# A change to a kernel

A Trainium2 kernel in raw Bass. Each change is traced through the code before it is run; then its result is given, and at the end why.

## The inputs

From the reference program:

~~~python
kernel_name = 'mk_adaln_d1_jaxref_r4_8db7de'
~~~

The reference program's inputs, by name, type and shape:

~~~text
L0_attn_in_features: float32 [8, 512, 256]
L0_attn_q_proj_weight: float32 [256, 256]
L0_attn_k_proj_weight: float32 [256, 256]
L0_attn_v_proj_weight: float32 [256, 256]
L0_attn_o_proj_weight: float32 [256, 256]
L0_ffn_ln_g: float32 [256]
L0_ffn_ln_b: float32 [256]
L0_ffn_wq: float32 [256, 256]
L0_ffn_wk: float32 [256, 256]
L0_ffn_wv: float32 [256, 256]
L0_ffn_wo: float32 [256, 256]
L0_ffn_gate_w: float32 [8, 256]
L0_ffn_w1: float32 [8, 256, 1024]
L0_ffn_b1: float32 [8, 1024]
L0_ffn_w2: float32 [8, 1024, 256]
L0_ffn_b2: float32 [8, 256]
L0_c: float32 [8, 256]
L0_wmod: float32 [256, 1536]
~~~

## The kernel

This version passes the check below. Parts that the changes do not touch are left out, as marked.

~~~python
from contextlib import ExitStack
import numpy as np
import concourse.bass as bass
from concourse import mybir
F32 = mybir.dt.float32
BF16 = mybir.dt.bfloat16
I32 = mybir.dt.int32
ALU = mybir.AluOpType
ACT = mybir.ActivationFunctionType
AX_X = mybir.AxisListType.X
P = 128
# ... lines 12 to 18 stand in the diff
WIDTH = (16, 8)
CAUSAL = (True, False)
M_PARTS = 3
SLICES = 8
# ... lines 23 to 25 left out
BLANK_SLICES = ((3, 7), (6, 7))
TILES = 2
TILE_ROWS = 64
PASSES = (2, 1)
MAX_ROW = 61
ONES_DMAS = 18
UNIT_HEADS = 8
GROUP = 4
BATCHES = 8
LOOPS = BATCHES - 2
UNITS = ((0, 1), (2, 3, 4, 5))
T_STEPS = 4
VALUES_SLOT = (3, 1)
ROWS_AFTER = 2
NORMALISE_AFTER = 3
TURN_SLOT = 1
LN_PIECES = 5 + ROOT_STEPS
def head_at(k):
    return k // 2 + k % 2 * (GROUP // 2)
def tile_rows(k):
    first = head_at(k) * TILES // GROUP * TILE_ROWS
    return slice(first, first + TILE_ROWS)
# ... lines 48 to 54 stand in the diff
def attention(main, lead, beside, handed=(), hand_on=None):
    out, waiting = [], {}
    for at, item in handed:
        waiting.setdefault(at, []).append(item)
    count = max(len(main), len(lead))
    early = set()
    for p in range(count):
        for half in (range(2), range(2, SLOTS)):
# ... lines 63 to 71 left out
            for k in half:
                for item in beside.pop(p * SLOTS + k, []):
                    if item[0] == "maxima_early":
                        if p + 1 < len(lead):
                            early.add(item[1])
                            out.append(("maxima", *lead[p + 1], item[1]))
                    elif item[0] == "values_early":
                        early.add("values")
# ... lines 80 to 89 stand in the diff
                waiting.setdefault((p + NORMALISE_AFTER, TURN_SLOT), []).append(("normalise", off, a, s // T_STEPS))
        if p < len(lead) and lead[p][2] % GROUP == GROUP - 1:
            waiting.setdefault((p + ROWS_AFTER, TURN_SLOT), []).append(("max_rows", lead[p][0], lead[p][1], lead[p][2] // GROUP))
    for p, k in sorted(waiting):
        if hand_on is None:
            out += waiting[p, k]
        else:
            hand_on += [((p - count, k), (i[0], i[1] - 1, *i[2:])) for i in waiting[p, k]]
    for slot in sorted(beside):
        assert slot >= count * SLOTS
        out += [item for item in beside[slot] if not item[0].endswith("_early")]
    return out
# ... lines 102 to 110 stand in the diff
    return [("layernorm", off, n, piece) for piece in range(LN_PIECES)]
def place_layernorm(plan, at, off, n, together=1):
    for piece, item in enumerate(layernorm_items(off, n)):
        place(plan, at + piece // together, [item])
# ... lines 115 to 131 stand in the diff
        for n in range(2, 4):
            items += [*in_pieces("expert_in", off, j, n), ("gelu", off, j, n)]
# ... lines 134 to 167 stand in the diff
    before += attention([], steps_of_attention(0, 1)[:LEAD], {}, hand_on=first)
    first = sorted((at, (i[0], i[1] + 1, *i[2:])) for at, i in first)
# ... lines 170 to 195 stand in the diff
    left = []
    loop = attention(steps_of_attention(0, 1) + steps_of_attention(2, 0), ahead, beside, first, left)
# ... lines 198 to 214 stand in the diff
    place_experts(beside, 0, n1 + 15)
    place(beside, n1 + 48, [("load_gate", 1), ("load_expert_in", 1, 0), ("load_expert_out", 1, 0)])
    place(beside, n1 + 56, [("bias_part", 1, 0), ("bias_columns", 1)])
    place_experts(beside, 1, 2 * n1 + 3)
    ahead = steps_of_attention(0, 1)[LEAD:] + steps_of_attention(1, 1)
    after = attention(steps_of_attention(0, 1) + steps_of_attention(1, 1), ahead, beside, first)
    after = [item for item in after if item != ("keep_x", 2)]
# ... lines 222 to 235 left out
BANKS = ("scores0", "scores1", "scores2", "max0", "max1", "max2", "out", "side")
# ... lines 237 to 239 left out
    for name, items in plan:
        count = dict.fromkeys(BANKS, 0)
        unfinished = set()
        assert len(set(items)) == len(items)
        for item in items:
# ... lines 245 to 259 left out
        for bank in BANKS:
            begun[bank] += turns * count[bank]
    return fills, per_loop
def build(nc, x, wq1, wk1, wv1, wo1, ln_g, ln_b, wq2, wk2, wv2, wo2, w1, b1, w2, b2, c, wmod, out):
    _, S, D = x.shape
    E, _, F = w1.shape
    T = S // P
    C = D // P
    FT = F // P
    EXP_TOK = S // 2
    assert S == 512 and D == 256 and T == 4 and C == 2 and EXP_TOK == 256
    plan = sections()
    fills, per_loop = number_fills(plan)
    q_dram = [nc.dram_tensor("q_parts0", (2, SLICES, D, S), BF16, kind="Internal").ap(),
              nc.dram_tensor("q_parts1", (2, C, SLICES, P, S), BF16, kind="Internal").ap()]
    k_dram = [nc.dram_tensor("k_parts0", (2, SLICES, D, S), BF16, kind="Internal").ap(),
              nc.dram_tensor("k_parts1", (2, C, SLICES, P, S), BF16, kind="Internal").ap()]
    mod_dram = nc.dram_tensor("mod_rows", (BATCHES, 4 * D), F32, kind="Internal").ap()
    with ExitStack() as ctx:
        def sb(name, shape, dt=F32):
            return ctx.enter_context(nc.sbuf_tensor(name, shape, dt))
# ... lines 281 to 284 left out
        region = {b: psum("bank_" + b, [P, 512])[:, :] for b in BANKS}
        outb, side = region["out"], region["side"]
        ident = sb("ident", [P, P])
        causal = sb("causal", [P, S])
# ... lines 289 to 293 left out
        w_qkv = [[sb("w%s%d" % (n, a), [P, C, D]) for n in "qkv"] for a in range(2)]
        w_o = [sb("wo%d" % a, [P, C, D]) for a in range(2)]
# ... lines 296 to 298 left out
        x_in = sb("x_in", [P, T, D])
        x_again = sb("x_again", [P, T, D])
        x1 = sb("x1", [P, T, D])
        x_res = sb("x_res", [P, T, D])
        normed = [sb("normed%d" % n, [P, T, D]) for n in range(2)]
        ffn_x = normed[1]
        ffn_xT_next = sb("ffn_xT_next", [P, C, S])
        ffn_xT = sb("ffn_xT", [P, C, S])
        act_T = sb("act_T", [P, C, S])
        parts = [sb("parts%s" % n, [P, 3, C, S], BF16) for n in "qk"]
        rest = sb("rest", [P, 2, S])
# ... lines 310 to 316 left out
        heads_T = sb("heads_T", [P, C, S])
# ... lines 318 to 320 left out
        mod_bc = sb("mod_bc", [P, 3, D])
# ... lines 322 to 330 left out
        mean_var = sb("mean_var", [P, 3, T, 2])
        rstd = sb("rstd", [P, 3, T])
# ... lines 333 to 338 stand in the diff
        gate_tmp = hidden_T[0:BATCHES, 4:8, :].rearrange("b (k i) d -> b k i d", k=2)
        def stage(tile, at, shape):
            n = shape[0] * shape[1]
            flat_tile = tile[:, :, :].rearrange("p a s -> p (a s)")[:, at:at + n]
# ... lines 343 to 348 left out
        filled = {b: sem("filled_" + b) for b in BANKS}
        drained = {b: sem("drained_" + b) for b in BANKS}
# ... lines 351 to 373 left out
        rstd_made = [sem("rstd_made%d" % n) for n in range(3)]
        normed_made = [sem("normed_made%d" % n) for n in range(3)]
        top_made = [sem("top_made%d" % a) for a in range(2)]
        second_made = [sem("second_made%d" % a) for a in range(2)]
        split_made = [sem("split_made%d" % a) for a in range(2)]
# ... lines 379 to 385 left out
        x1_made = sem("x1_made")
# ... lines 387 to 395 left out
        def number(fill):
            return fill[1]
        def wait(eng, semaphore, value):
            if value > 0:
                eng.wait_ge(semaphore, value)
        def filled_by(name, item):
            return fills[name, item] if (name, item) in fills else fills[name, (*item, 0)]
        def walk(eng, share, in_pieces=False, start=False):
            for name, items in plan:
                if (name == "start") != start:
                    continue
                if not in_pieces:
                    items = [i[:-1] if i[0] in PIECES else i for i in items
                             if i[0] not in PIECES or i[-1] == PIECES[i[0]] - 1]
                for turn in range(LOOPS if name == "loop" else 1):
                    for item in items:
                        if item[0] in share:
                            fs = [(bank, turn * per_loop[bank] + n) for bank, n in filled_by(name, item)]
                            share[item[0]](item[1] + turn + (LOOPS if name == "after" else 0), fs, *item[2:])
# ... lines 415 to 443 left out
        def _(sp):
            for j in range(2):
                sp.sem_inc(y_stored[j], 1)
            sp.sem_inc(y_made, 1)
            def load_x(b, f):
# ... lines 449 to 455 stand in the diff
                sp.dma_start(mod_bc[:, :, :].rearrange("p v d -> p (v d)"),
                             mod_dram[b, 0:3 * D].partition_broadcast(P)).then_inc(mod_loaded, 16)
            def load_gate(b, f):
                wait(sp, y_made, 2 * b + 1)
                sp.dma_start(gb_bc[:, :], mod_dram[b, 3 * D:4 * D].partition_broadcast(P)).then_inc(gate_loaded, 16)
# ... lines 461 to 463 left out
            def expert_in(b, f, j, n):
                hidden_fill[0] = f[0]
            def load_expert_in(b, f, j):
# ... lines 467 to 469 left out
                else:
                    bank, _ = hidden_fill[0]
                    wait(sp, filled[bank], number(hidden_fill[0]) + 1)
                sp.dma_start(w_in[:, :, :], w1[e].rearrange("(c p) n -> p c n", p=P)).then_inc(w_in_loaded, 16)
            def load_expert_out(b, f, j):
# ... lines 475 to 483 stand in the diff
                for at, (part, n, again) in zip(FIRST_SLICES[a], (Q_COPIES, K_COPIES)[t], strict=True):
                    src = parts[t][:, part:part + 1, oc, :].broadcast_to([P, n, S]) if again else parts[t][:, part:part + n, oc, :]
                    sp.dma_start(dst[:, at:at + n, :], src).then_inc(parts_stored[a], 16)
            def stacks(b, f, u):
                a = 0 if u in UNITS[0] else 1
                d = WIDTH[a]
                buf = buffer_of(u, b)
                wait(sp, parts_stored[a], 16 * copies * (b + 1))
                wait(sp, *buffer_free(u, b))
                at = u % 2 * UNIT_HEADS
# ... lines 494 to 559 left out
        def _(pool):
# ... lines 561 to 567 left out
                               pattern=[[-1, P]], channel_multiplier=1).then_inc(const_made, 1)
            pool.affine_select(out=causal[:, S - P:S], in_=causal[:, S - P:S], compare_op=ALU.is_ge, fill=MASKED,
# ... lines 570 to 586 stand in the diff
                n = 4 * groups * b + 4 * g
                buf = g % 2
                wait(pool, drained["side"], number(f[0]) + 1)
# ... lines 590 to 592 left out
                else:
                    other, count = previous(a, b)
# ... lines 595 to 604 left out
            def scores(b, f, a, s, k):
                if not CAUSAL[a] or k < GROUP - 1:
                    return
                bank, _ = f[0]
# ... lines 609 to 613 left out
            def ffn_input(b, f, half):
                for t in range(2 * half, 2 * half + 2):
                    wait(pool, normed_made[1], T * b + t + 1)
                    pool.tensor_tensor(ffn_x[:, t, :], normed[1][:, t, :], mod_bc[:, 1, :], ALU.mult).then_inc(ffn_scaled, 1)
# ... lines 618 to 629 stand in the diff
                (bank, _), = f
                wait(pool, res_made, T * (b + 1))
                wait(pool, drained[bank], number(f[0]) + 1)
                pool.tensor_tensor(y_out[:, j, :, :], y_out[:, j, :, :], x_res[:, 2 * j:2 * j + 2, :], ALU.add)\
                    .then_inc(y_made, 1)
            def bias_part(b, f, piece):
# ... lines 636 to 666 stand in the diff
                    return
                (bank, _), = f
                wait(act, filled[bank], number(f[0]) + 1)
                if n == 1:
                    nc.scalar.activation(ffn_xT_next[:, cc, :], region[bank], ACT.Copy).then_inc(drained[bank], 1)
                else:
                    nc.scalar.activation(act_T[:, cc, :], region[bank], ACT.Identity, bias=lnb_T[:, cc:cc + 1],
                                         scale=lng_T[:, cc:cc + 1]).then_inc(drained[bank], 1)
            def scores(b, f, a, s, k):
                q0 = (s % T) * P if CAUSAL[a] else 0
                if k == 0:
                    if s >= 2:
                        wait(act, values_done[a], steps_of[a] * b + s - 1)
                    else:
                        other, count = previous(a, b)
                        wait(act, values_done[other], steps_of[other] * count - 1 + s)
                bank, _ = f[0]
# ... lines 684 to 692 stand in the diff
                groups = [h // GROUP for h in HEADS]
                if g >= 2:
                    wait(act, sums_inverted[a], groups[a] * b + g - 1)
                else:
                    other, count = previous(a, b)
                    wait(act, sums_inverted[other], groups[other] * count)
                nc.scalar.activation(out_raw[:, g % 2, :], outb[:, :], ACT.Copy).then_inc(drained["out"], 1)
            def head_features(b, f, a, cc):
                (bank, _), = f
                wait(act, filled[bank], number(f[0]) + 1)
                nc.scalar.activation(heads_T[:, cc, :], region[bank], ACT.Copy).then_inc(drained[bank], 1)
# ... lines 704 to 709 stand in the diff
                if n == 0:
# ... lines 711 to 713 left out
                for k in range(2):
                    ins = nc.scalar.activation(hidden_T[:, 2 * n + k, :], region[bank][:, k * 256:(k + 1) * 256],
                                               ACT.Gelu, bias=b1_cur[:, j, 2 * n + k:2 * n + k + 1])
                ins.then_inc(drained[bank], 1)
            def keep_v(b, f):
                wait(act, values_done[1], steps_of[1] * b)
                nc.scalar.activation(v_tile[1][:, :, :, 0:WIDTH[1]], v_next[:, :, :, :], ACT.Copy).then_inc(v_kept, 1)
            def ffn_sum(b, f, mc):
                sum_fill[0] = f[0]
            sum_fill = {}
            def keep_x(b, f):
                if sum_fill:
                    bank, _ = sum_fill[0]
# ... lines 727 to 734 stand in the diff
            for k in range(4):
                pe.matmul(outb[:, k * P:(k + 1) * P], zeros[:, :], zeros[:, :], start=True, stop=True)
            maxb = (region["max0"], region["max1"])
            pe.wait_ge(weights_in, 16 * 9)
            n = 0
            for i in range(4):
                for ic in range(C):
                    if n >= 2:
                        pe.wait_ge(pro_drained, n - 1)
                    for oc in range(C):
                        ins = pe.transpose(maxb[n % 2][:, oc * P:(oc + 1) * P], stage_w[i][:, oc, ic * P:(ic + 1) * P],
# ... lines 746 to 767 left out
            def start_fill(f):
                bank, _ = f
                wait(pe, drained[bank], number(f))
            def to_features(b, f, n, cc):
                (bank, _), = f
                start_fill(f[0])
                if n == 1:
                    wait(pe, ffn_x_made, T * (b + 1))
                    src = ffn_x
                else:
                    wait(pe, normed_made[n], T * (b + 1))
                    src = normed[n % 2]
                for t in range(T):
                    ins = pe.transpose(region[bank][:, t * P:(t + 1) * P], src[:, t, cc * P:(cc + 1) * P], ident[:, :])
                ins.then_inc(filled[bank], 1)
            def wait_drained(fs, into=None):
                for bank, n in {bank: (bank, n) for bank, n in sorted(fs)}.values():
                    if bank != into:
                        wait(pe, drained[bank], number((bank, n)) + 1)
            features_fill, scores_fill = {}, {}
# ... lines 788 to 815 stand in the diff
                u = unit_of(a, g * GROUP)
                buf = buffer_of(u, b)
                if g * GROUP % UNIT_HEADS == 0 and qt == 0 and k == 0:
                    wait(pe, stack_loaded[u], 16 * stack_dmas[u] * (b + 1))
                bank, _ = f[0]
# ... lines 821 to 861 left out
            def values(b, f, a, s):
                g, kt = s // T, s % T
                q0 = kt * P if CAUSAL[a] else 0
                if kt == 0:
                    start_fill(f[0])
                    if a == 1 and s == 0:
                        wait(pe, v_kept, b + 1)
                bank, _ = scores_fill[s % 2]
                wait(pe, drained[bank], number(scores_fill[s % 2]) + 1)
                if CAUSAL[a]:
                    wait(pe, masked_made, T * HEADS[a] // GROUP * b + s + 1)
                for k in range(GROUP):
                    ins = pe.matmul(outb[32 * k:32 * k + WIDTH[a] + 1, q0:S], v_tile[a][:, kt, g * GROUP + k, :],
                                    probs[s % 2][:, k, q0:S], start=(kt == 0), stop=(kt == T - 1),
                                    skip_group_check=True)
                ins.then_inc(values_done[a], 1)
# ... lines 878 to 889 left out
            def head_features(b, f, a, cc):
# ... lines 891 to 894 left out
                for t in range(T):
                    ins = pe.transpose(region[bank][:, t * P:(t + 1) * P], heads[:, t, cc * P:(cc + 1) * P], ident[:, :])
                ins.then_inc(filled[bank], 1)
                heads_fill[cc] = f[0]
            heads_fill = {}
            turned_fill = {}
# ... lines 901 to 916 stand in the diff
                    wait_drained(heads_fill.values(), bank)
                    start_fill(f[0])
                ins = pe.matmul(region[bank], w_o[1][:, cc, mc * P:(mc + 1) * P], heads_T[:, cc, :],
# ... lines 920 to 925 left out
            def expert_in(b, f, j, n, k):
# ... lines 927 to 941 left out
            def expert_out(b, f, j, k, part):
# ... lines 943 to 948 left out
                for ft in range(2 * part, 2 * part + 2):
                    ins = pe.matmul(region[bank][:, 0:D], hidden_T[:, ft, k * P:(k + 1) * P],
# ... lines 951 to 953 left out
            walk(pe, {"to_features": to_features_noted, "qk": qk, "v": v, "maxima": maxima,
                      "max_rows": max_rows, "scores": scores, "values": values, "normalise": normalise_noted,
                      "head_features": head_features, "attention_out": attention_out, "ffn_sum": ffn_sum,
                      "expert_in": expert_in, "expert_out": expert_out}, in_pieces=True)
        @block.vector
# ... lines 959 to 989 stand in the diff
                    for t in range(2 * piece, 2 * piece + 2):
                        v.bn_stats(stats[:, n, t, :], src[:, t, :]).then_inc(stats_made[n], 1)
                elif piece == 2:
# ... lines 993 to 1009 stand in the diff
                (bank, _), = f
                if cc == 0:
                    v.tensor_copy(mod_cur[:, :], mod_T[:, :, b:b + 1].rearrange("p k b -> p (k b)"))\
                        .then_inc(mod_cur_made, 1)
                wait(dve, filled[bank], number(f[0]) + 1)
                if cc == 0:
# ... lines 1016 to 1031 stand in the diff
                bank, _ = f[0]
                wait(dve, filled[bank], number(f[0]) + 1)
                at = head_at(k) * T + qt
                dst = neg_max[:, g % 2, at:at + 1]
# ... lines 1036 to 1051 left out
            def normalise(b, f, a, g):
# ... lines 1053 to 1057 left out
                v.reciprocal(inv, turned[:, :, :, d]).then_inc(sums_inverted[a], 1)
                wait(dve, sums_inverted[a], groups * b + g + 1)
# ... lines 1060 to 1074 stand in the diff
                for j in range(2):
                    v.tensor_copy(b1_cur[:, j, :], b1_T[:, (b * 2 + j) % E * FT:((b * 2 + j) % E + 1) * FT]).then_inc(b1_made, 1)
            def ffn_sum(b, f, mc):
# ... lines 1078 to 1081 left out
            def expert_out(b, f, j, k):
# ... lines 1083 to 1142 left out
def kernel(**inputs):
# ... lines 1144 to 1147 left out
    for name in _INS:
        a = np.ascontiguousarray(inputs[name])
        arrays[f"in_{name}_dram"] = a
        args.append(nc.dram_tensor(f"in_{name}_dram", a.shape, mybir.dt.from_np(a.dtype), kind="ExternalInput").ap())
# ... lines 1152 to 1157 left out
~~~

## The check

Each version is built for the chip and then run in the instruction-level simulator with its race detector on. The run must end, and the outputs must be finite and agree with the reference within bounds. A version can fail by a data race, a semaphore race, a deadlock, NaN or inf, wrong values, a read of memory that it has not written, or a refusal by the build. The simulator fills memory that was never written with NaN and refuses most reads of bytes that still belong to an earlier tile.

## Change 1, to the kernel above

~~~diff
--- before.py
+++ after.py
@@ -12,7 +12,8 @@
 LN_EPS = 1e-5
 GATE_MIN = 0.25
 NEWTON = 3
-ROOT_STEPS = 3 + 3 * NEWTON
+GUESS_STEPS = 3
+ROOT_STEPS = GUESS_STEPS + 1 + 4 * NEWTON
 MASKED = -1e30
 LEAD = 8
 HEADS = (16, 32)
@@ -48,7 +49,7 @@
 def column_of(a, g, i, k):
     per = GROUP // TILES
     return (g % (UNIT_HEADS // GROUP) * PASSES[a] + i) * per + head_at(k) % per
-PIECES = {"qk": 2, "v": 2, "attention_out": 2, "ffn_sum": 2, "expert_in": 2, "expert_out": 4}
+PIECES = {"ffn_sum": 2, "expert_in": 2, "expert_out": 4}
 SLOTS = GROUP
 def in_pieces(*item):
     return [(*item, part) for part in range(PIECES[item[0]])]
@@ -80,10 +81,16 @@
                         out.append(("values", *main[p]))
                     else:
                         out.append(item)
-        if p < len(main) and "values" in early:
-            early.discard("values")
-        elif p < len(main):
-            waiting.setdefault((p + 1, VALUES_SLOT[main[p][1]]), []).append(("values", *main[p]))
+        if p < len(main):
+            off, a, s = main[p]
+            at = (p + 1, VALUES_SLOT[a])
+            if "values" in early:
+                early.discard("values")
+            else:
+                waiting.setdefault(at, []).append(("values", *main[p]))
+            if s % T_STEPS == T_STEPS - 1:
+                half = p * 2 + 2 + VALUES_SLOT[a] // 2 + 1
+                waiting.setdefault((half // 2, half % 2 * 2 + 1), []).append(("sums_out", *main[p]))
         if p < len(main):
             off, a, s = main[p]
             if s % T_STEPS == T_STEPS - 1:
@@ -102,9 +109,9 @@
 def place(plan, at, items, every=1):
     for n, item in enumerate(items):
         plan.setdefault(at + n * every, []).append(item)
-def place_together(plan, ats, items):
+def place_at(plan, ats, items):
     for at, item in zip(ats, items, strict=True):
-        plan.setdefault(at, []).extend(in_pieces(*item))
+        plan.setdefault(at, []).extend(in_pieces(*item) if item[0] in PIECES else [item])
 def steps_of_attention(off, a):
     return [(off, a, s) for s in range(T_STEPS * HEADS[a] // GROUP)]
 def layernorm_items(off, n):
@@ -115,17 +122,18 @@
 def features_items(off, n):
     return [("to_features", off, n, c) for c in range(2)]
 def v_items(a, off):
-    return [("v", off, a, half) for half in range(2)]
+    return [("v", off, a, t) for t in range(T_STEPS)]
 def qk_items(a, off):
-    return [("qk", off, a, t, oc) for t in range(2) for oc in range(2)]
+    return [("qk", off, a, t, oc, half) for t in range(2) for oc in range(2) for half in range(2)]
 def out_items(off):
-    return [("attention_out", off, half) for half in range(2)]
+    return [("attention_out", off, t) for t in range(T_STEPS)]
 def place_experts(plan, off, at):
     place(plan, at, [("head_features", off, 1, 0), ("head_features", off, 1, 1)], SLOTS)
-    place_together(plan, (at + 2 * SLOTS, at + 3 * SLOTS), [("ffn_sum", off, 0), ("ffn_sum", off, 1)])
+    place_at(plan, (at + 2 * SLOTS, at + 3 * SLOTS), [("ffn_sum", off, 0), ("ffn_sum", off, 1)])
     place(plan, at + 3 * SLOTS, [("keep_x", off + 1)])
     for j, start in ((0, at + 4 * SLOTS), (1, at + 8 * SLOTS)):
         items = plan.setdefault(start, [])
+        items.append(("gelu_table", off, j))
         for n in range(2):
             items += [*in_pieces("expert_in", off, j, n), ("gelu", off, j, n)]
         items += [("values_early",), ("maxima_early", 0), ("maxima_early", 1)]
@@ -134,34 +142,32 @@
         items += [("maxima_early", 2), ("maxima_early", 3)]
         if j == 0:
             items.append(("load_expert_in", off, 1))
-        place_together(plan, (start + SLOTS, start + 2 * SLOTS), [("expert_out", off, j, k) for k in range(2)])
+        place_at(plan, (start + 2, start + 2 * SLOTS), [("expert_out", off, j, k) for k in range(2)])
         if j == 0:
             plan[start + 2 * SLOTS].append(("load_expert_out", off, 1))
 def sections():
     start = [("load_x", 0), *layernorm_items(0, 0)]
     before = [("load_mod", 0), *features_items(0, 0), ("load_x", 1)]
-    for item in v_items(0, 0) + qk_items(0, 0):
-        before += in_pieces(*item)
+    before += v_items(0, 0) + qk_items(0, 0)
     before += [("stacks", 0, 0), ("stacks", 0, 1), *layernorm_items(1, 0), *features_items(1, 0),
                ("load_residual", 0), ("load_gate", 0)]
     ahead = steps_of_attention(0, 0) + steps_of_attention(1, 0)
     before += attention([], ahead[:LEAD], {})
     beside = {}
-    place_together(beside, (1, 5, 9, 13), qk_items(0, 1))
+    place_at(beside, range(1, 17, 2), qk_items(0, 1))
     place(beside, 18, [("stacks", 1, 0)])
     place(beside, 36, [("stacks", 1, 1)])
-    for item in v_items(0, 1):
-        beside.setdefault(67, []).extend(in_pieces(*item))
+    place_at(beside, (67, 67, 69, 69), v_items(0, 1))
     place(beside, 76, [("head_features", 0, 0, 0), ("head_features", 0, 0, 1)])
-    place_together(beside, (78, 80), out_items(0))
+    place_at(beside, (78, 78, 80, 80), out_items(0))
     place(beside, 82, [("load_residual", 1)])
     place_layernorm(beside, 82, 0, 1, 4)
     place(beside, 87, [("ffn_input", 0, 0), ("ffn_input", 0, 1), ("load_mod", 1)])
     place(beside, 93, features_items(0, 1))
     place_layernorm(beside, 90, 0, 2, 4)
     place(beside, 96, features_items(0, 2))
-    place_together(beside, (98, 100), v_items(1, 0))
-    place_together(beside, (103, 106, 109, 112), qk_items(1, 0))
+    place_at(beside, (98, 98, 100, 100), v_items(1, 0))
+    place_at(beside, (103, 103, 106, 106, 109, 109, 111, 111), qk_items(1, 0))
     place(beside, 114, [("stacks", 0, 2), ("stacks", 0, 3), ("keep_v", 0), ("keep_x", 0)])
     first = []
     before += attention(steps_of_attention(0, 0) + steps_of_attention(1, 0), ahead[LEAD:], beside, hand_on=first)
@@ -170,26 +176,27 @@
     n1 = SLOTS * T_STEPS * HEADS[1] // GROUP
     beside = {}
     place(beside, 0, [("load_x", 2), ("load_expert_in", 0, 0), ("load_expert_out", 0, 0), ("stacks", 0, 4)])
-    place(beside, 2, [("bias_part", 0, 0), ("bias_columns", 0)])
-    place(beside, 11, [("head_features", 1, 0, 0), ("head_features", 1, 0, 1)], 4)
+    place(beside, 7, [("bias_part", 0, 0), ("bias_columns", 0)])
+    place_at(beside, (11, 13), [("head_features", 1, 0, 0), ("head_features", 1, 0, 1)])
     place_layernorm(beside, 12, 2, 0)
-    place_together(beside, (23, 27), out_items(1))
+    place_at(beside, (15, 17, 19, 23), out_items(1))
     place(beside, 28, [("load_residual", 2)])
-    place(beside, 31, features_items(2, 0), 4)
-    place_together(beside, (39, 43), v_items(0, 2))
+    place_at(beside, (29, 33), features_items(2, 0))
+    place_at(beside, range(35, 67, 4), qk_items(0, 2))
+    place_at(beside, range(67, 83, 4), v_items(0, 2))
     place(beside, 35, [("stacks", 0, 5)])
-    place_together(beside, (47, 51, 55, 59), qk_items(0, 2))
-    place(beside, 34, layernorm_items(1, 1), 2)
-    place(beside, 68, [("ffn_input", 1, 0), ("ffn_input", 1, 1), ("load_mod", 2)])
-    place(beside, 79, features_items(1, 1), 4)
-    place_layernorm(beside, 78, 1, 2)
-    place(beside, 71, [("stacks", 2, 0)])
-    place(beside, 97, features_items(1, 2), 2)
-    place_together(beside, (103, 107), v_items(1, 1))
+    place(beside, 26, layernorm_items(1, 1), 2)
+    place(beside, 60, [("ffn_input", 1, 0), ("ffn_input", 1, 1), ("load_mod", 2)])
+    place_at(beside, (77, 81), features_items(1, 1))
+    place_layernorm(beside, 70, 1, 2)
+    place(beside, 75, [("stacks", 2, 0)])
+    place_at(beside, (91, 93), features_items(1, 2))
+    place_at(beside, (95, 97, 99, 103), v_items(1, 1))
     place(beside, 103, [("stacks", 2, 1)])
-    place_together(beside, (111, 115, 119, 123), qk_items(1, 1))
-    place(beside, n1 + 7, [("stacks", 1, 2), ("keep_v", 1)])
-    place(beside, n1 + 35, [("stacks", 1, 3)])
+    place_at(beside, range(107, 139, 4), qk_items(1, 1))
+    place(beside, n1 + 7, [("keep_v", 1)])
+    place(beside, n1 + 18, [("stacks", 1, 2)])
+    place(beside, n1 + 36, [("stacks", 1, 3)])
     place_experts(beside, 0, n1 + 15)
     place(beside, n1 + 64, [("load_gate", 1)])
     ahead = steps_of_attention(0, 1)[LEAD:] + steps_of_attention(2, 0) + steps_of_attention(1, 1)[:LEAD]
@@ -198,17 +205,17 @@
     assert first == sorted(left)
     beside = {}
     place(beside, 0, [("stacks", 0, 4), ("load_expert_in", 0, 0), ("load_expert_out", 0, 0)])
-    place(beside, 2, [("bias_part", 0, 0), ("bias_columns", 0)])
-    place(beside, 11, [("head_features", 1, 0, 0), ("head_features", 1, 0, 1)], 4)
-    place_together(beside, (19, 23), out_items(1))
-    place_layernorm(beside, 26, 1, 1, 2)
-    place(beside, 35, [("ffn_input", 1, 0), ("ffn_input", 1, 1)])
-    place(beside, 43, features_items(1, 1), 4)
-    place_layernorm(beside, 42, 1, 2, 2)
+    place(beside, 7, [("bias_part", 0, 0), ("bias_columns", 0)])
+    place_at(beside, (11, 13), [("head_features", 1, 0, 0), ("head_features", 1, 0, 1)])
+    place_at(beside, (15, 17, 19, 23), out_items(1))
+    place_layernorm(beside, 24, 1, 1, 2)
+    place(beside, 34, [("ffn_input", 1, 0), ("ffn_input", 1, 1)])
+    place_layernorm(beside, 44, 1, 2, 2)
     place(beside, 35, [("stacks", 0, 5)])
-    place(beside, 53, features_items(1, 2), 2)
-    place_together(beside, (59, 63), v_items(1, 1))
-    place_together(beside, (67, 71, 75, 79), qk_items(1, 1))
+    place_at(beside, (55, 57), features_items(1, 2))
+    place_at(beside, (59, 61, 63, 65, 67, 71, 75, 77), qk_items(1, 1))
+    place_at(beside, (79, 81, 83, 87), v_items(1, 1))
+    place_at(beside, (91, 93), features_items(1, 1))
     for u, at in zip(UNITS[1], (88, 103, 135, 167), strict=True):
         place(beside, at, [("stacks", 1, u)])
     place(beside, n1 + 3, [("keep_v", 1)])
@@ -333,6 +340,7 @@
         root = sb("root", [P, 3, 2, T])
         c_T = sb("c_T", [P, C, BATCHES])
         silu = sb("silu", [P, 3, C, BATCHES])
+        spare = sb("spare", [P, 1])
         ones = y_out[0:P // SLICES, 0, :, :].rearrange("p t d -> p (t d)").bitcast(BF16)[:, 0:S]
         blank = x_res[:, :, :].rearrange("p t d -> p (t d)").bitcast(BF16).rearrange("p (i s) -> p i s", s=S)
         mod_row = hidden_T[0:BATCHES, 0:4, :]
@@ -449,7 +457,7 @@
                 wait(sp, normed_made[0], T * b)
                 sp.dma_start(x_in[:, :, :], x[b].rearrange("(t p) d -> p t d", p=P)).then_inc(x_loaded, 16)
             def load_residual(b, f):
-                wait(sp, x1_made, 2 * b)
+                wait(sp, x1_made, T * b)
                 sp.dma_start(x_again[:, :, :], x[b].rearrange("(t p) d -> p t d", p=P)).then_inc(residual_loaded, 16)
             def load_mod(b, f):
                 wait(sp, ffn_x_made, T * b)
@@ -475,9 +483,10 @@
                 e = (b * 2 + j) % E
                 wait(sp, y_made, 2 * b + j + 1)
                 sp.dma_start(w_out[:, :, :], w2[e].rearrange("(f p) n -> p f n", p=P)).then_inc(w_out_loaded, 16)
-            def qk(b, f, a, t, oc):
-                n = 2 * t + oc
-                wait(sp, split_made[a], 4 * b + n + 1)
+            def qk(b, f, a, t, oc, half):
+                if half == 0:
+                    return
+                wait(sp, split_made[a], 8 * b + 2 * (2 * t + oc) + 2)
                 dram = (q_dram, k_dram)[t][a][b % 2]
                 dst = dram[:, oc * P:(oc + 1) * P, :] if a == 0 else dram[oc]
                 dst = dst.rearrange("i p s -> p i s")
@@ -570,17 +579,18 @@
                                base=0, pattern=[[-1, P]], channel_multiplier=1).then_inc(const_made, 1)
             pool.memset(ones, 1.0).then_inc(ones_made, 1)
             pool.memset(blank, 0.0).then_inc(ones_made, 1)
-            def qk(b, f, a, t, oc):
-                n = 4 * b + 2 * t + oc
-                buf = (2 * t + oc) % 2
+            def qk(b, f, a, t, oc, half):
+                n = 8 * b + 2 * (2 * t + oc) + half
+                buf = oc % 2
+                cols = slice(half * (S // 2), (half + 1) * (S // 2))
                 bank, _ = f[0]
                 wait(pool, drained[bank], number(f[0]) + 1)
                 if t == 0 and oc == 0:
                     other, count = previous(a, b)
                     wait(pool, parts_stored[other], 16 * copies * count)
-                pool.tensor_copy(parts[t][:, 1, oc, :], rest[:, buf, :]).then_inc(second_made[a], 1)
+                pool.tensor_copy(parts[t][:, 1, oc, cols], rest[:, buf, cols]).then_inc(second_made[a], 1)
                 wait(pool, second_made[a], n + 1)
-                pool.tensor_tensor(parts[t][:, 2, oc, :], rest[:, buf, :], parts[t][:, 1, oc, :], ALU.subtract)\
+                pool.tensor_tensor(parts[t][:, 2, oc, cols], rest[:, buf, cols], parts[t][:, 1, oc, cols], ALU.subtract)\
                     .then_inc(split_made[a], 1)
             def max_rows(b, f, a, g):
                 groups = HEADS[a] // GROUP
@@ -618,12 +628,11 @@
                 for t in range(2 * half, 2 * half + 2):
                     wait(pool, ffn_scaled, T * b + t + 1)
                     pool.tensor_tensor(ffn_x[:, t, :], ffn_x[:, t, :], mod_bc[:, 2, :], ALU.add).then_inc(ffn_x_made, 1)
-            def attention_out(b, f, half):
-                (bank, _), = f
-                rows = slice(2 * half, 2 * half + 2)
+            def attention_out(b, f, t):
+                (bank, _), = f
                 wait(pool, residual_loaded, 16 * (b + 1))
                 wait(pool, drained[bank], number(f[0]) + 1)
-                pool.tensor_tensor(x1[:, rows, :], x1[:, rows, :], x_again[:, rows, :], ALU.add).then_inc(x1_made, 1)
+                pool.tensor_tensor(x1[:, t, :], x1[:, t, :], x_again[:, t, :], ALU.add).then_inc(x1_made, 1)
             def expert_out(b, f, j, k):
                 if k == 0:
                     return
@@ -636,31 +645,68 @@
                 wait(pool, gate_loaded, 48 * (b + 1))
                 for j in range(2):
                     pool.tensor_tensor(b2_bc[:, j, :], b2_bc[:, j, :], gb_bc[:, :], ALU.mult).then_inc(bias_gated, 1)
-                wait(pool, x1_made, 2 * (b + 1))
+                wait(pool, x1_made, T * (b + 1))
                 for j in range(2):
                     wait(pool, bias_gated, 2 * b + j + 1)
                     for t in range(2 * j, 2 * j + 2):
                         pool.tensor_tensor(x_res[:, t, :], x1[:, t, :], b2_bc[:, j, :], ALU.add).then_inc(res_made, 1)
-            walk(pool, {"qk": qk, "max_rows": max_rows, "scores": scores, "ffn_input": ffn_input, "bias_part": bias_part,
+            turned_fill = {}
+            def to_features(b, f, n, cc):
+                turned_fill[n] = f[0]
+            def layernorm(b, f, n, piece):
+                src = (x_in, x1, ffn_x)[n]
+                dst = normed[n % 2]
+                step = piece - 3
+                if step < GUESS_STEPS:
+                    return
+                if step < ROOT_STEPS:
+                    newton_step(b, n, step)
+                    return
+                half = step - ROOT_STEPS
+                if half == 0:
+                    wait(pool, rstd_made[n], ROOT_STEPS * (b + 1))
+                    for user in ((0, 2), (1,), (0, 2))[n]:
+                        if user in turned_fill:
+                            bank, _ = turned_fill[user]
+                            wait(pool, filled[bank], number(turned_fill[user]) + 1)
+                for t in range(2 * half, 2 * half + 2):
+                    pool.tensor_scalar(dst[:, t, :], src[:, t, :], mean_var[:, n, t, 0:1], rstd[:, n, t:t + 1],
+                                       ALU.subtract, ALU.mult).then_inc(normed_made[n], 1)
+            def newton_step(b, n, part):
+                a, y, t = root[:, n, 0, :], rstd[:, n, :], root[:, n, 1, :]
+                wait(pool, rstd_made[n], ROOT_STEPS * b + part)
+                if part == GUESS_STEPS:
+                    ins = pool.tensor_scalar(a, a, -0.5, None, ALU.mult)
+                elif part % 4 == 0:
+                    ins = pool.tensor_tensor(t, y, y, ALU.mult)
+                elif part % 4 == 1:
+                    ins = pool.tensor_tensor(t, t, a, ALU.mult)
+                elif part % 4 == 2:
+                    ins = pool.tensor_scalar(t, t, 1.5, None, ALU.add)
+                else:
+                    ins = pool.tensor_tensor(y, t, y, ALU.mult)
+                ins.then_inc(rstd_made[n], 1)
+            walk(pool, {"layernorm": layernorm}, start=True)
+            walk(pool, {"layernorm": layernorm, "to_features": to_features, "qk": qk, "max_rows": max_rows, "scores": scores, "ffn_input": ffn_input, "bias_part": bias_part,
                         "attention_out": attention_out, "expert_out": expert_out})
         @block.scalar
         def _(act):
             act.wait_ge(small_in, 64)
             nc.scalar.activation(silu[:, 0, :, :], c_T[:, :, :], ACT.Exp, scale=-1.0).then_inc(silu_exp, 1)
-            def qk(b, f, a, t, oc):
+            def qk(b, f, a, t, oc, half):
                 (bank, n), = f
                 wait(act, filled[bank], number(f[0]) + 1)
-                if t == 0 and oc == 0:
+                if t == 0 and oc == 0 and half == 0:
                     other, count = previous(a, b)
                     wait(act, parts_stored[other], 16 * copies * count)
-                nc.scalar.activation(parts[t][:, 0, oc, :], region[bank], ACT.Copy).then_inc(top_made[a], 1)
-            def v(b, f, a, half):
+                cols = slice(half * (S // 2), (half + 1) * (S // 2))
+                nc.scalar.activation(parts[t][:, 0, oc, cols], region[bank][:, 0:S // 2], ACT.Copy).then_inc(top_made[a], 1)
+            def v(b, f, a, t):
                 (bank, n), = f
                 wait(act, filled[bank], number(f[0]) + 1)
                 d = WIDTH[a]
                 dst = v_tile[0] if a == 0 else v_next
-                nc.scalar.activation(dst[:, 2 * half:2 * half + 2, :, 0:d],
-                                     region[bank].rearrange("p (t h d) -> p t h d", t=2, d=d), ACT.Copy)\
+                nc.scalar.activation(dst[:, t, :, 0:d], region[bank][:, 0:D].rearrange("p (h d) -> p h d", d=d), ACT.Copy)\
                     .then_inc(drained[bank], 1)
             def to_features(b, f, n, cc):
                 if n == 0:
@@ -684,9 +730,7 @@
                 wait(act, filled[bank], number(f[0]) + 1)
                 nc.scalar.activation(probs[s % 2][:, head_at(k), q0:S], region[bank][:, q0:S], ACT.Exp,
                                      scale=float(WIDTH[a]) ** -0.5).then_inc(drained[bank], 1)
-            def values(b, f, a, s):
-                if s % T != T - 1:
-                    return
+            def sums_out(b, f, a, s):
                 g = s // T
                 steps = T * HEADS[a] // GROUP
                 wait(act, values_done[a], steps * b + s + 1)
@@ -704,6 +748,8 @@
             hidden_fill = {}
             def expert_in(b, f, j, n):
                 hidden_fill[n] = f[0]
+            def gelu_table(b, f, j):
+                nc.scalar.activation(spare[:, :], causal[:, 0:1], ACT.Gelu)
             def gelu(b, f, j, n):
                 bank, _ = hidden_fill[n]
                 wait(act, filled[bank], number(hidden_fill[n]) + 1)
@@ -727,8 +773,8 @@
                     wait(act, drained[bank], number(sum_fill[0]) + 1)
                 nc.scalar.activation(ffn_xT[:, :, :], ffn_xT_next[:, :, :], ACT.Copy).then_inc(x_kept, 1)
             walk(act, {"keep_v": keep_v, "keep_x": keep_x, "ffn_sum": ffn_sum,
-                       "qk": qk, "v": v, "to_features": to_features, "scores": scores, "values": values,
-                       "head_features": head_features, "expert_in": expert_in, "gelu": gelu})
+                       "qk": qk, "v": v, "to_features": to_features, "scores": scores, "sums_out": sums_out,
+                       "head_features": head_features, "expert_in": expert_in, "gelu_table": gelu_table, "gelu": gelu})
         @block.tensor
         def _(pe):
             pe.wait_ge(const_made, 7)
@@ -788,28 +834,25 @@
             def to_features_noted(b, f, n, cc):
                 to_features(b, f, n, cc)
                 features_fill[n, cc] = f[0]
-            def qk(b, f, a, t, oc, cc):
-                (bank, _), = f
-                if cc == 0:
-                    if t == 0 and oc == 0:
-                        wait_drained([features_fill[2 * a, c2] for c2 in range(C)], bank)
-                    start_fill(f[0])
-                ins = pe.matmul(region[bank], w_qkv[a][t][:, cc, oc * P:(oc + 1) * P], act_T[:, cc, :],
-                                start=(cc == 0), stop=(cc == C - 1))
-                if cc == C - 1:
-                    ins.then_inc(filled[bank], 1)
-            def v(b, f, a, half, k):
-                (bank, _), = f
-                if k == 0:
-                    if half == 0:
-                        wait_drained([features_fill[2 * a, cc] for cc in range(C)], bank)
-                    start_fill(f[0])
-                t = 2 * half + k
+            def qk(b, f, a, t, oc, half):
+                (bank, _), = f
+                if t == 0 and oc == 0 and half == 0:
+                    wait_drained([features_fill[2 * a, c2] for c2 in range(C)], bank)
+                start_fill(f[0])
+                cols = slice(half * (S // 2), (half + 1) * (S // 2))
                 for cc in range(C):
-                    ins = pe.matmul(region[bank][:, k * D:(k + 1) * D], act_T[:, cc, t * P:(t + 1) * P],
-                                    w_qkv[a][2][:, cc, :], start=(cc == 0), stop=(cc == C - 1))
-                if k == 1:
-                    ins.then_inc(filled[bank], 1)
+                    ins = pe.matmul(region[bank][:, 0:S // 2], w_qkv[a][t][:, cc, oc * P:(oc + 1) * P], act_T[:, cc, cols],
+                                    start=(cc == 0), stop=(cc == C - 1))
+                ins.then_inc(filled[bank], 1)
+            def v(b, f, a, t):
+                (bank, _), = f
+                if t == 0:
+                    wait_drained([features_fill[2 * a, cc] for cc in range(C)], bank)
+                start_fill(f[0])
+                for cc in range(C):
+                    ins = pe.matmul(region[bank][:, 0:D], act_T[:, cc, t * P:(t + 1) * P], w_qkv[a][2][:, cc, :],
+                                    start=(cc == 0), stop=(cc == C - 1))
+                ins.then_inc(filled[bank], 1)
             maxima_fill, pair_bank = {}, {}
             def maxima(b, f, a, s, k):
                 g, qt = s // T, s % T
@@ -901,16 +944,13 @@
             def normalise_noted(b, f, a, g):
                 normalise(b, f, a, g)
                 turned_fill[0] = f[0]
-            def attention_out(b, f, half, k):
-                (bank, _), = f
-                if k == 0:
-                    start_fill(f[0])
-                t = 2 * half + k
+            def attention_out(b, f, t):
+                (bank, _), = f
+                start_fill(f[0])
                 for cc in range(C):
-                    ins = pe.matmul(region[bank][:, k * D:(k + 1) * D], heads_T[:, cc, t * P:(t + 1) * P],
-                                    w_o[0][:, cc, :], start=(cc == 0), stop=(cc == C - 1))
-                if k == 1:
-                    ins.then_inc(filled[bank], 1)
+                    ins = pe.matmul(region[bank][:, 0:D], heads_T[:, cc, t * P:(t + 1) * P], w_o[0][:, cc, :],
+                                    start=(cc == 0), stop=(cc == C - 1))
+                ins.then_inc(filled[bank], 1)
             def ffn_sum(b, f, mc, cc):
                 (bank, _), = f
                 if cc == 0:
@@ -959,31 +999,23 @@
         def _(dve):
             v = nc.vector
             maxb = (region["max0"], region["max1"])
-            def inverse_root(b, n, part):
+            def first_guess(b, n, part):
                 a, y, t = root[:, n, 0, :], rstd[:, n, :], root[:, n, 1, :]
-                def then(ins):
-                    ins.then_inc(rstd_made[n], 1)
                 if part:
                     wait(dve, rstd_made[n], ROOT_STEPS * b + part)
                 if part == 0:
-                    then(v.tensor_scalar(a, mean_var[:, n, :, 1], LN_EPS, None, ALU.add))
+                    ins = v.tensor_scalar(a, mean_var[:, n, :, 1], LN_EPS, None, ALU.add)
                 elif part == 1:
-                    then(v.tensor_scalar(t.bitcast(I32), a.bitcast(I32), 1, None, ALU.logical_shift_right))
-                elif part == 2:
-                    then(v.tensor_scalar(y.bitcast(I32), t.bitcast(I32), -1.0, float(0x5F3759DF), ALU.mult, ALU.add))
-                elif part % 3 == 0:
-                    then(v.scalar_tensor_tensor(out=t, in0=y, scalar=-0.5, in1=y, op0=ALU.mult, op1=ALU.mult))
-                elif part % 3 == 1:
-                    then(v.tensor_tensor(t, t, a, ALU.mult))
+                    ins = v.tensor_scalar(t.bitcast(I32), a.bitcast(I32), 1, None, ALU.logical_shift_right)
                 else:
-                    then(v.scalar_tensor_tensor(out=y, in0=t, scalar=1.5, in1=y, op0=ALU.add, op1=ALU.mult))
+                    ins = v.tensor_scalar(y.bitcast(I32), t.bitcast(I32), -1.0, float(0x5F3759DF), ALU.mult, ALU.add)
+                ins.then_inc(rstd_made[n], 1)
             def layernorm(b, f, n, piece):
                 src = (x_in, x1, ffn_x)[n]
-                dst = normed[n % 2]
                 if n == 0 and piece == 0:
                     wait(dve, x_loaded, 16 * (b + 1))
                 elif n == 1 and piece < 2:
-                    wait(dve, x1_made, 2 * b + piece + 1)
+                    wait(dve, x1_made, T * b + 2 * piece + 2)
                 elif n == 2 and piece < 2:
                     wait(dve, ffn_x_made, T * b + 2 * piece + 2)
                 if piece < 2:
@@ -993,17 +1025,10 @@
                     for t in range(T):
                         wait(dve, stats_made[n], T * b + t + 1)
                         v.bn_aggr(mean_var[:, n, t, :], stats[:, n, t, :]).then_inc(moments_made[n], 1)
-                elif piece < 3 + ROOT_STEPS:
+                elif piece < 3 + GUESS_STEPS:
                     if piece == 3:
                         wait(dve, moments_made[n], T * (b + 1))
-                    inverse_root(b, n, piece - 3)
-                else:
-                    half = piece - 3 - ROOT_STEPS
-                    if half == 0:
-                        wait(dve, rstd_made[n], ROOT_STEPS * (b + 1))
-                    for t in range(2 * half, 2 * half + 2):
-                        v.tensor_scalar(dst[:, t, :], src[:, t, :], mean_var[:, n, t, 0:1], rstd[:, n, t:t + 1],
-                                        ALU.subtract, ALU.mult).then_inc(normed_made[n], 1)
+                    first_guess(b, n, piece - 3)
             def to_features(b, f, n, cc):
                 if n:
                     return
@@ -1016,16 +1041,17 @@
                     wait(dve, mod_cur_made, b + 1)
                 v.tensor_scalar(act_T[:, cc, :], region[bank], mod_cur[:, C + cc:C + cc + 1], mod_cur[:, cc:cc + 1],
                                 ALU.mult, ALU.add).then_inc(drained[bank], 1)
-            def qk(b, f, a, t, oc):
-                (bank, _), = f
-                n = 2 * t + oc
-                wait(dve, top_made[a], 4 * b + n + 1)
-                if n >= 2:
-                    wait(dve, split_made[a], 4 * b + n - 1)
+            def qk(b, f, a, t, oc, half):
+                (bank, _), = f
+                n = 2 * (2 * t + oc) + half
+                wait(dve, top_made[a], 8 * b + n + 1)
+                if n >= 4:
+                    wait(dve, split_made[a], 8 * b + n - 3)
                 else:
                     other, count = previous(a, b)
-                    wait(dve, split_made[other], 4 * count)
-                v.tensor_tensor(rest[:, n % 2, :], region[bank], parts[t][:, 0, oc, :], ALU.subtract)\
+                    wait(dve, split_made[other], 8 * count)
+                cols = slice(half * (S // 2), (half + 1) * (S // 2))
+                v.tensor_tensor(rest[:, oc % 2, cols], region[bank][:, 0:S // 2], parts[t][:, 0, oc, cols], ALU.subtract)\
                     .then_inc(drained[bank], 1)
             def maxima(b, f, a, s, k):
                 g, qt = s // T, s % T
@@ -1060,15 +1086,13 @@
                 dst = heads[:, :, g * GROUP * d:(g + 1) * GROUP * d].rearrange("p t (k d) -> p t k d", d=d)
                 v.tensor_tensor(dst, turned[:, :, :, 0:d], inv.unsqueeze(3).broadcast_to([P, T, GROUP, d]), ALU.mult)\
                     .then_inc(drained["side"], 1)
-            def attention_out(b, f, half):
+            def attention_out(b, f, t):
                 (bank, _), = f
                 wait(dve, filled[bank], number(f[0]) + 1)
-                if half == 0:
+                if t == 0:
                     wait(dve, mod_loaded, 16 * (b + 1))
                     wait(dve, res_made, T * b)
-                rows = slice(2 * half, 2 * half + 2)
-                v.tensor_tensor(x1[:, rows, :], region[bank].rearrange("p (t d) -> p t d", t=2),
-                                mod_bc[:, 0:1, :].broadcast_to([P, 2, D]), ALU.mult).then_inc(drained[bank], 1)
+                v.tensor_tensor(x1[:, t, :], region[bank][:, 0:D], mod_bc[:, 0, :], ALU.mult).then_inc(drained[bank], 1)
             def bias_columns(b, f):
                 if b > 0:
                     wait(dve, y_made, 2 * b + 1)
~~~

### Trace

**Step 1. Hunks in order.**
- `ROOT_STEPS` goes from 12 to 3 + 1 + 4*3 = 16, so `LN_PIECES = 5 + ROOT_STEPS` goes from 17 to 21.
- `PIECES` loses qk, v and attention_out. `attention()` gains a `sums_out` item per finished group.
- `place_together` becomes `place_at`. v and attention_out become four items of one row tile, and qk becomes eight half-width items.
- Expert placement gains `gelu_table`, and the first expert_out moves to `start + 2`.
- The slots of all three sections move.
- A tile `spare` [P,1] is added.
- SP: `x1_made` counts T per batch, and qk waits on `split_made` in units of 8.
- Pool: qk works on half columns, attention_out per t. New `to_features`, `layernorm` and `newton_step` take over `rstd_made`, `normed_made`, `root`, `rstd` and `normed`.
- ACT: half-width qk, per-t v, `sums_out`, `gelu_table`.
- PE: one fill per half or per t in qk, v and attention_out.
- DVE: keeps moments and the first three root steps, and loses the Newton steps and the normalisation.

**Step 2. Does the split of qk keep its counts?** DVE sets `n = 2 * (2 * t + oc) + half`, running 0 to 7, and waits `top_made` 8b+n+1. For n = 4 (t=1, oc=0, half=0) it waits `split_made` 8b+1, which is the Pool step n=0 that read `rest[:, 0, 0:256]`, the same buffer and columns. For n = 7 it waits 8b+4, which is n=3, with `oc % 2 = 1` and half 1 in both. For n < 4 it waits `8 * count` of `split_made[other]`, both from `previous(a, b)`. SP waits 8b + 2*(2t+oc) + 2, so for t=1, oc=1 that is 8b+8. The PE writes 256 fp32 columns, inside one bank. These counts agree.

**Step 3. Does `x1_made` still count right?** Pool increments once per t, four per batch. DVE's layernorm waits `T * b + 2 * piece + 2`, giving 2 and 4 in batch 0. SP waits `T * b`, and bias_part waits `T * (b + 1)`. Consistent.

**Step 4. Is the Newton arithmetic right?** Part 3 makes a = -0.5·v. Parts 4 to 7 give t = y·y, t·a, t+1.5, y = t·y. Parts 8 to 11 and 12 to 15 repeat them. Each Pool part waits `ROOT_STEPS * b + part`, so the chain passes from DVE (0 to 2) to Pool (3 to 15) by count. All operands are SBUF; the Trainium skill's bar on GpSimd touching PSUM is not met here, because mean_var, rstd, root, x1 and normed all come from `sb`. The arithmetic is sound.

**Step 5. Can DVE's part 0 of the next batch overtake Pool?** For n=0, statistics wait `x_loaded`, whose load waits `normed_made[0], T * b`, made by Pool after its last root step. For n=1 and n=2 the statistics wait for `x1_made` or `ffn_x_made`, which Pool issues after the earlier batch's normalisation. `mean_var` and `root` are therefore not overwritten early.

**Step 6. Where does `sums_out` land?** For a=0, `half = 2p + 2 + 1 + 1`, hence (p+2, 1). When the next group is a=0 too, its first values sits at (p+2, 3), after it. For a=1, 2p+3 gives (p+1, 3), with the next a=1 values at (p+2, 1). Normalise is at (p+3, 1), later in both cases. In these cases the order holds.

**Step 7. Do the producer slots still precede the consumer slots now that a layernorm has 21 pieces?** `place_layernorm` puts piece i at `at + piece // together`. On Pool, `step = piece - 3`, and `half = step - ROOT_STEPS` is 0 at piece 19 and 1 at piece 20.

First section: `place_layernorm(beside, 82, 0, 1, 4)` spans 82 to 87, and ffn_input starts at 87 and is placed afterwards, so it follows in the list. `90, 0, 2, 4` spans 90 to 95, with features at 96. Good.

Last section: `24, 1, 1, 2` spans 24 to 34, with ffn_input at 34 appended after. `44, 1, 2, 2` spans 44 to 54, with features at 55. Good.

**Step 8. The loop section, layernorm n=0.** `place_layernorm(beside, 12, 2, 0)` spans 12 to 32, with pieces 19 and 20 at slots 31 and 32. `place_at(beside, (29, 33), features_items(2, 0))` puts `("to_features", 2, 0, 0)` at slot 29, before them. The printed loop pops `beside` at `p * SLOTS + k` with k ascending, so slot 29 is emitted before slot 31.

In turn 0, the PE reaches that item for b = 2 and executes `wait(pe, normed_made[n], T * (b + 1))`, a wait for 12, while batches 0 and 1 have given 8. PE stalls there. That alone would be a stall only, if Pool could go on.

Pool also walks `to_features`: at slot 29 it does `turned_fill[n] = f[0]`, so `turned_fill[0]` is now this new fill of batch 2. At slot 31, piece 19 has `half == 0` and loops over users (0, 2): `wait(pool, filled[bank], number(turned_fill[user]) + 1)`. This asks for the fill that the PE has yet to make. PE increments `filled[bank]` only on its transposes after the wait for 12, and `normed_made[0]` is incremented only by Pool after this wait. PE waits for Pool and Pool waits for PE. The cycle closes on every schedule.

**Step 9. The loop section, layernorm n=1.** `place(beside, 26, layernorm_items(1, 1), 2)` spans 26 to 66: piece 17 at 60, 19 at 64, 20 at 66. `place(beside, 60, [("ffn_input", 1, 0), ...])` puts ffn_input at 60 and 61. Pool's ffn_input begins `wait(pool, normed_made[1], T * b + t + 1)`; for b = 1, t = 0 that is 5. The count then is 4, from batch 0. The increments to 5 and beyond are Pool's own, at slots 64 and 66 of the same in-order queue. Pool would wait for itself. Seventeen pieces from 26 would have ended at 58; twenty-one do not. This is a second, independent hang.

**Step 10. The remaining loop placements.** `place_layernorm(beside, 70, 1, 2)` spans 70 to 90, with features(1, 2) at 91 and 93, in order. Features(1, 1) are at 77 and 81, after ffn_input. `gelu_table` writes only `spare`, which nothing printed reads.

**Step 11. Could something else be met first?** The layernorm of batch 1 in the opening section places all pieces ahead of its features, so `turned_fill[0]` there is batch 0's fill, already issued; that part runs. An assertion in `number_fills` is partly left out and cannot be judged; the printed ones check duplicates. No certain race appears before loop slot 29.

**Step 12. Forecast.** The first fault met is the PE and Pool cycle in turn 0 of the loop (slots 29 and 31), with Pool's self-wait at slot 60 behind it. Both are certain from the printed slots, so the run should hang.

Verdict before the run: it deadlocks (chance of passing: 4 in 100).

### Result

The version deadlocked.

~~~text
DeadlockException: Deadlock detected!
simulate(): machine quiescent with 15 timeline(s) still parked — deadlock:
  Core 0: PE waits for PL, PL waits for PE.
  Core 0: PE is stuck at I-10139 (Matmult, kernel.py:827): normed_made0 (Sem146) is 8 and must be >= 12. PL I-1741 (TensorScalarPtr, kernel.py:673) would add 1, but comes 1 instruction after I-1740, where PL is stuck; 23 more instructions would add to it.
  Core 0: PL is stuck at I-1740 (EventSemaphore, just before kernel.py:673): filled_side (Sem107) is 76 and must be >= 77. PE I-10142 (Matmult, kernel.py:827) would add 1, but comes 3 instructions after I-10139, where PE is stuck; 499 more instructions would add to it.
  Core 0: ACT is stuck at I-4542 (Activation, kernel.py:731): filled_scores0 (Sem100) is 54 and must be >= 55. PE I-10145 (Matmult, kernel.py:901) would add 1, but comes 5 instr
~~~

## Trying a fix

Step 8 found it: `normed_made0` at 8 of 12 is PE's wait, `filled_side` at 76 of 77 Pool's, because piece 19 sits at slot 31, behind `to_features` at 29. Step 9's self-wait is the same slip; 21 pieces need room. The message is cut at ACT.

~~~diff
--- before.py
+++ after.py
@@ -179,5 +179,5 @@
     place(beside, 7, [("bias_part", 0, 0), ("bias_columns", 0)])
     place_at(beside, (11, 13), [("head_features", 1, 0, 0), ("head_features", 1, 0, 1)])
-    place_layernorm(beside, 12, 2, 0)
+    place_layernorm(beside, 8, 2, 0)
     place_at(beside, (15, 17, 19, 23), out_items(1))
     place(beside, 28, [("load_residual", 2)])
@@ -187,5 +187,5 @@
     place(beside, 35, [("stacks", 0, 5)])
     place(beside, 26, layernorm_items(1, 1), 2)
-    place(beside, 60, [("ffn_input", 1, 0), ("ffn_input", 1, 1), ("load_mod", 2)])
+    place(beside, 67, [("ffn_input", 1, 0), ("ffn_input", 1, 1), ("load_mod", 2)])
     place_at(beside, (77, 81), features_items(1, 1))
     place_layernorm(beside, 70, 1, 2)
~~~

Pieces now span slots 8 to 28, ahead of the features at 29. The second layernorm ends at 66, `ffn_input` follows at 67 and 68, and the third starts its statistics at 70. No bank fill, count or tile size moves. `load_mod` at 69 still precedes the next turn's `attention_out`. The remaining risk is a fault later in the loop, such as in the moved expert items, which the hang concealed. Chance of passing: 77 in 100.

The patched version passed the check.

The pass confirms that with both placements moved the run ends and agrees with the reference; the patched version was not run on a chip. The patch cures the fault and keeps the change whole. It gives up distance: `ffn_input` and `load_mod` come seven slots later, and piece 0 of the third layernorm, at 70, follows `ffn_input`'s second half, at 68, closely. No run tested either hunk alone, so the step 9 hang is recounted, not shown.

## Why change 1 failed

The deciding rule is from the code: a queue takes its waits in plan order, so a producer's item placed after the item that waits for it hangs the run once the producer in turn needs that waiting item or one behind it, or stands behind it in the same queue.

Before the change 17 pieces filled slots 12 to 28, with features from 31, and 34 to 66, with `ffn_input` from 68. A chip would hang too, since the waits cannot be met; the Trainium skill's page on debugging hangs names unsatisfiable waits as a usual cause (not run).

The trace in hindsight. Step 8 decided it: slots 29 and 31, the wait for 12 against 8, and the overwritten `turned_fill[0]` all match the message. The message's 1 + 23 pending increments are the 24 of batches 2 to 7.

Step 9's second hang recounts: pieces 17, 19 and 20 at 60, 64 and 66, with `ffn_input` at 60 needing 5 of 4. It was not run by itself, since Pool stopped earlier. The patched version lacks it: the pieces still end at 66, and `ffn_input` starts at 67. Step 11 left the unprinted assertions of `number_fills` open; the run got past the build, which settles them.

To carry over. When a change lengthens a multi-piece item in a hand-placed schedule, recompute its last slot at every placement and compare it with the first consumer's slot. When work moves to another engine, check which fill its recorded-fill wait names at that slot.
